# A change to a kernel

A Trainium2 kernel in raw Bass. Each change is traced through the code before it is run; then its result is given, and at the end why.

## The inputs

From the reference program:

~~~python
kernel_name = 'mk_lm_tower_d1_tok_ids512_r4_5c5a82'
~~~

The reference program's inputs, by name, type and shape:

~~~text
x: int32 [16, 512]
L0_tok_W: float32 [128, 50257]
L0_attn_W1: float32 [128, 10]
L0_attn_W2: float32 [10, 128]
L0_ffn_router_w1: float32 [128, 128]
L0_ffn_router_b1: float32 [128]
L0_ffn_router_w2: float32 [8, 128]
L0_ffn_router_b2: float32 [8]
L0_ffn_norm_s_w: float32 [128]
L0_ffn_norm_s_b: float32 [128]
L0_ffn_norm_t_w: float32 [128]
L0_ffn_norm_t_b: float32 [128]
L0_ffn_sp_in_w: float32 [4, 384, 128]
L0_ffn_sp_in_b: float32 [4, 384]
L0_ffn_sp_out_w: float32 [4, 128, 128]
L0_ffn_sp_out_b: float32 [4, 128]
L0_ffn_tq_w: float32 [4, 128, 128]
L0_ffn_tq_b: float32 [4, 128]
L0_ffn_tk_w: float32 [4, 128, 128]
L0_ffn_tk_b: float32 [4, 128]
L0_ffn_tv_w: float32 [4, 128, 128]
L0_ffn_tv_b: float32 [4, 128]
L0_ffn_tp_w: float32 [4, 128, 128]
L0_ffn_tp_b: float32 [4, 128]
L0_ffn_cross_in_w: float32 [384, 128]
L0_ffn_cross_in_b: float32 [384]
L0_ffn_cross_out_w: float32 [128, 128]
L0_ffn_cross_out_b: float32 [128]
L0_ffn_norm_mlp_w: float32 [128]
L0_ffn_norm_mlp_b: float32 [128]
L0_ffn_mlp_w1: float32 [512, 128]
L0_ffn_mlp_b1: float32 [512]
L0_ffn_mlp_w2: float32 [128, 512]
L0_ffn_mlp_b2: float32 [128]
~~~

## The kernel

This version passes the check below. Parts that the changes do not touch are left out, as marked.

~~~python
from contextlib import ExitStack
import concourse.bass as bass
from concourse import mybir
ALU = mybir.AluOpType
ACT = mybir.ActivationFunctionType
AX_X = mybir.AxisListType.X
F32 = mybir.dt.float32
BF16 = mybir.dt.bfloat16
I32 = mybir.dt.int32
U32 = mybir.dt.uint32
P = 128
B, T = 16, 512
NB = T // P
H, HD = 8, 16
K = 4
F = 4 * P
NPART = 3
Q_PARTS = (0, 0, 0, 1, 1, 2)
K_PARTS = (0, 1, 2, 0, 1, 0)
NPROD = len(Q_PARTS)
RA = NPROD * HD
RB = RA + NPART
# ... lines 23 to 26 left out
NEG = -1e30
# ... lines 28 to 39 left out
TILES = H * NB
RL, RC = 3, 3
# ... lines 42 to 50 left out
def exists(b):
    return not isinstance(b, int) or 0 <= b < B
# ... lines 53 to 59 left out
def desk_use(name, b):
    if name[0] in "qkv" and name[1] == "S" and isinstance(b, int) and b == 0:
# ... lines 62 to 68 left out
def unit_no(kind, b):
    if kind == "C":
        return 3 * B - 1 if isinstance(b, int) and b == B - 1 else 3 * b + 4
    if isinstance(b, int) and b == 0:
        return "ST".index(kind)
    return 3 * b - 1 + "ST".index(kind)
def ring_place(kind, b, n, ring):
    steady = {"S": -1, "T": 0, "C": 4}
    u = unit_no(kind, b) if isinstance(b, int) else steady[kind] % 3
    assert 3 * TILES % ring == 0
    return (TILES * u + n) % ring
def at_least(eng, sem, value):
    if not isinstance(value, int) or value > 0:
        eng.wait_ge(sem, value)
def program(nc, x_ids, table, w12, router_w1, router_b1, router_w2, router_b2, norms, s_in, s_out, t_in, t_out,
            c_in, c_out, c_bias, mlp_w1, mlp_b1, mlp_w2, mlp_b2, out):
    out_v = out.rearrange("b (n p) d -> b p n d", p=P)
    with ExitStack() as ctx:
        ident = ctx.enter_context(nc.sbuf_tensor("ident", [P, P], F32))
        low = ctx.enter_context(nc.sbuf_tensor("low", [P, 1], F32))
        high = ctx.enter_context(nc.sbuf_tensor("high", [P, 1], F32))
        eps_t = ctx.enter_context(nc.sbuf_tensor("eps_t", [P, NB], F32))
        minus_half = ctx.enter_context(nc.sbuf_tensor("minus_half", [P, NB], F32))
        norm_cols = ctx.enter_context(nc.sbuf_tensor("norm_cols", [P, 6], F32))
        expert = ctx.enter_context(nc.sbuf_tensor("expert", [1, 2 * B], I32))
        X = ctx.enter_context(nc.sbuf_tensor("X", [P, B * NB, P + 2], F32))
        xhatT = ctx.enter_context(nc.sbuf_tensor("xhatT", [P, B, T], F32))
        psum = ctx.enter_context(nc.psum_tensor("psum", [P, 8, 512], F32))
        scrap = ctx.enter_context(nc.sbuf_tensor("scrap", [1, 1], F32))
        shared = (scrap, ident, low, high, eps_t, minus_half, norm_cols, expert, X, xhatT, psum)
# ... lines 99 to 117 left out
def embed_and_mix(nc, shared, x_ids, table, w12, router_w1, router_b1, router_w2, router_b2, norms, out_v):
    scrap, ident, low, high, eps_t, minus_half, norm_cols, expert, X, xhatT, psum = shared
    with ExitStack() as ctx:
        def sb(name, shape, dt=F32):
            return ctx.enter_context(nc.sbuf_tensor(name, shape, dt))
        def sem(name):
            return ctx.enter_context(nc.semaphore(name))
# ... lines 125 to 147 left out
        parts = sb("parts", [64, NPART, B, T], BF16)
        qsd = sb("qsd", [P, B, T], BF16)
        ksd = sb("ksd", [P, B, T], BF16)
        mx = sb("mx", [P, B * NB])
# ... lines 152 to 154 left out
        probs = sb("probs", [P, 2, NB, T])
# ... lines 156 to 164 left out
        rem = xhatT[0:64, :, :]
        loaded = sem("loaded")
        consts = sem("consts")
# ... lines 168 to 177 left out
        scored = sem("scored")
        reduced = sem("reduced")
# ... lines 180 to 182 left out
        logits_in = sem("logits_in")
        exped = sem("exped")
# ... lines 185 to 203 left out
        with nc.Block() as block:
            @block.sync
            def _(sp):
# ... lines 207 to 213 left out
                def stack(pair):
# ... lines 215 to 217 left out
                    for g in range(NPROD):
                        sp.dma_start(qsd[HD * g:HD * g + HD, both, :], parts[0:HD, Q_PARTS[g], both, :])\
                            .then_inc(stacked, 16)
                        sp.dma_start(ksd[HD * g:HD * g + HD, both, :], parts[32:32 + HD, K_PARTS[g], both, :])\
# ... lines 222 to 225 left out
                for half in range(2):
                    sp.wait_ge(neg_step, 5 * half + 5)
                    for k in range(NPART):
                        sp.dma_start(qsd[RA + k:RA + k + 1, B // 2 * half:B // 2 * half + B // 2, :]
# ... lines 230 to 240 left out
            def _(pool):
                nc.gpsimd.memset(ident[:], 0.0)
# ... lines 243 to 245 left out
                nc.gpsimd.iota(place[:], pattern=[[1, K]], base=-K, channel_multiplier=0,
                               allow_small_or_imprecise_dtypes=True).then_inc(consts, 1)
                pool.wait_ge(consts, 1)
                nc.gpsimd.affine_select(out=ident[:], in_=ident[:], compare_op=ALU.not_equal, fill=1.0, base=0,
                                        pattern=[[-1, P]], channel_multiplier=1).then_inc(consts, 1)
# ... lines 251 to 259 left out
                def low_part(b):
                    pool.wait_ge(lr_mid, b + 1)
                    nc.gpsimd.tensor_tensor(parts[:, 2, b, :], rem[:, b, :], parts[:, 1, b, :], ALU.subtract)\
                        .then_inc(lr_lo, 1)
                for b in range(B + LO_LAG):
                    if exists(b):
                        fetch(b)
                    if exists(b - LO_LAG):
                        low_part(b - LO_LAG)
                def root(stats, var, done, number, mv, vare, rstd, used=None):
                    pool.wait_ge(stats, number + 1)
                    at_least(pool, done, number)
                    nc.gpsimd.tensor_tensor(vare[:], mv[:, :, 1], eps_t[:], ALU.add).then_inc(var, 1)
# ... lines 273 to 283 left out
            def _(dve):
# ... lines 285 to 293 left out
                def normalise(to, source, mv, rstd, done):
                    for n in range(NB):
                        last = nc.vector.tensor_scalar(to(n), source(n), mv[:, n, 0:1], rstd[:, n:n + 1],
                                                       ALU.subtract, ALU.mult)
                    last.then_inc(done, 1)
                nc.vector.memset(X[:, :, P:P + 1], 1.0)
                nc.vector.memset(ksd[RA:RA + 32, :, :], 1.0)
                dve.wait_ge(consts, 2)
                nc.vector.tensor_reduce(high[:], ident[:].rearrange("p (j r) -> p j r", r=32)[:, :, HD:32],
                                        mybir.AxisListType.XY, ALU.add).then_inc(halves, 1)
                dve.wait_ge(halves, 1)
                nc.vector.tensor_scalar(low[:], high[:], -1.0, 1.0, ALU.mult, ALU.add)
                def negate(half):
                    dve.wait_ge(max_turned, half + 1)
                    nc.vector.tensor_scalar(ng[:, half, :], psum[0:B * NB // 2, MAXIMA, 0:P], -1.0, None, ALU.mult)\
# ... lines 309 to 312 left out
                    nc.vector.tensor_tensor(ng_r[:, half, :], ng[:, half, :], ng_p[:, half, 0, :], ALU.subtract)\
# ... lines 314 to 317 left out
                    nc.vector.tensor_tensor(ng_p[:, half, 2, :], ng_r[:, half, :], ng_p[:, half, 1, :], ALU.subtract)\
                        .then_inc(neg_step, 1)
                def first_norm(b, odd):
# ... lines 321 to 326 left out
                    if exists(b - MAX_LAG):
                        for k in range(2):
                            dve.wait_ge(scored, 2 * (b - MAX_LAG) + k + 1)
                            nc.vector.tensor_reduce(mx[:, bass.ds(NB * (b - MAX_LAG) + 2 * k, 2)],
                                                    psum[:, 2 * k:2 * k + 2, :], AX_X, ALU.max).then_inc(reduced, 1)
# ... lines 332 to 339 left out
                    if exists(b - 1):
                        dve.wait_ge(lr_hi, b)
                        nc.vector.tensor_tensor(rem[:, bass.ds(b - 1, 1), :].rearrange("p o t -> p (o t)"),
                                                psum[0:64, LR, :],
                                                parts[:, 0, bass.ds(b - 1, 1), :].rearrange("p o t -> p (o t)"),
                                                ALU.subtract).then_inc(lr_rem, 1)
                halves_of_pairs(dve, first_norm, (MAX_LAG + 1) // 2, B // 2, (B + MAX_LAG + 1) // 2)
                negate(1)
                def second_norms(b, odd):
                    if exists(b):
                        dve.wait_ge(summed, b + 1)
                        sums = psum[:, 4:6, :].rearrange("p a (c e) -> p a c e", c=2)
# ... lines 352 to 354 left out
                        for n in range(NB):
                            last = nc.vector.scalar_tensor_tensor(
                                out=tokens(h, b, n), in0=sums[:, n // 2, n % 2, 0:P], scalar=rsum[:, n:n + 1],
                                in1=tokens(h, b, n), op0=ALU.mult, op1=ALU.add)
# ... lines 359 to 379 left out
                nc.vector.tensor_copy(pooled[:], psum[:, POOLED, 0:B]).then_inc(r_dve, 1)
                dve.wait_ge(r_pe, 2)
                nc.vector.tensor_tensor(rl[:], psum[0:B, 1, 0:2 * K], rb2[:], ALU.add).then_inc(r_dve, 1)
                dve.wait_ge(r_dve, 2)
                nc.vector.tensor_reduce(rsc[:, 0:1], rl[:], AX_X, ALU.max).then_inc(r_dve, 1)
# ... lines 385 to 391 left out
                nc.vector.tensor_reduce(rsc[:, 4:6], rl[:].rearrange("b (a k) -> b a k", a=2), AX_X, ALU.max)\
                    .then_inc(r_dve, 1)
                dve.wait_ge(r_dve, 7)
                for a in range(2):
                    last = nc.vector.scalar_tensor_tensor(out=rpen[:, K * a:K * a + K], in0=rl[:, K * a:K * a + K],
                                                          scalar=rsc[:, 4 + a:5 + a], in1=place[:],
                                                          op0=ALU.is_ge, op1=ALU.mult)
                last.then_inc(r_dve, 1)
                dve.wait_ge(r_dve, 8)
                nc.vector.tensor_reduce(rid[:], rpen[:].rearrange("b (a k) -> b a k", a=2), AX_X, ALU.min)\
                    .then_inc(r_dve, 1)
                dve.wait_ge(r_dve, 9)
                nc.vector.tensor_scalar(rid_i[:], rid[:], float(K), float(K - 1), ALU.add, ALU.min).then_inc(r_dve, 1)
            @block.scalar
            def _(act):
                def factors(b, odd):
# ... lines 408 to 411 left out
                    if exists(b - 1):
                        act.wait_ge(lr_ready, b)
                        nc.scalar.activation(parts[:, 0, bass.ds(b - 1, 1), :].rearrange("p o t -> p (o t)"),
                                             psum[0:64, LR, :], ACT.Copy).then_inc(lr_hi, 1)
                    if exists(b - 2):
                        act.wait_ge(lr_rem, b - 1)
                        nc.scalar.activation(parts[:, 1, bass.ds(b - 2, 1), :], rem[:, bass.ds(b - 2, 1), :], ACT.Copy)\
                            .then_inc(lr_mid, 1)
                    if exists(b):
                        act.wait_ge(turned1, b + 1)
                        at_least(act, lr_ready, b)
                        nc.scalar.activation(xT[:], psum[:, TURN, :], ACT.Copy).then_inc(xT_ready, 1)
# ... lines 424 to 427 left out
                def soften(b, odd):
                    act.wait_ge(logits_in, b + 1)
                    at_least(act, summed, b - 1)
                    nc.scalar.activation(probs[:, odd, :, :], psum[:, 0:4, :], ACT.Exp, scale=SCALE_D).then_inc(exped, 1)
                def keep(b, odd):
# ... lines 433 to 436 left out
                    nc.scalar.activation(xhatT[:, bass.ds(b, 1), :].rearrange("p o t -> p (o t)"),
                                         psum[:, TURN, :], ACT.Copy).then_inc(xhatT_kept, 1)
# ... lines 439 to 455 left out
                nc.scalar.activation(rh[:], psum[:, 0, 0:B], ACT.Gelu, bias=rb1[:]).then_inc(r_act, 1)
# ... lines 457 to 459 left out
            def _(pe):
                pe.wait_ge(consts, 2)
                pe.wait_ge(loaded, 16 * LOADS)
                def turn_maxima(half):
                    pe.wait_ge(reduced, B * half + B)
                    at_least(pe, neg_step, 5 * half)
                    nc.tensor.transpose(psum[0:B * NB // 2, MAXIMA, 0:P],
                                        mx[:, B * NB // 2 * half:B * NB // 2 * (half + 1)], ident[:])\
                        .then_inc(max_turned, 1)
                def factors(b, odd):
                    if isinstance(b, int) and b == HALF_AT:
                        turn_maxima(0)
                    if exists(b - SCORE_LAG):
                        c = b - SCORE_LAG
                        pe.wait_ge(stacked, 16 * 2 * NPROD * (pair_of(c, odd) + 1))
                        for n in range(NB):
                            if n % 2 == 0:
                                at_least(pe, reduced, 2 * c - 1 + n // 2)
                            last = nc.tensor.matmul(
                                psum[:, n, :], qsd[0:RA, bass.ds(c, 1), P * n:P * n + P].rearrange("p o t -> p (o t)"),
                                ksd[0:RA, bass.ds(c, 1), :].rearrange("p o t -> p (o t)"), start=True, stop=True)
                            if n % 2 == 1:
                                last.then_inc(scored, 1)
                    if exists(b):
                        pe.wait_ge(normed1, b + 1)
                        at_least(pe, xT_ready, b)
                        for n in range(NB):
                            last = nc.tensor.transpose(psum[:, TURN, P * n:P * n + P], xs[:, odd, n, :], ident[:])
                        last.then_inc(turned1, 1)
                    if exists(b):
                        pe.wait_ge(xT_ready, b + 1)
                        at_least(pe, lr_rem, b)
                        nc.tensor.matmul(psum[0:64, LR, :], w12_t[:], xT[:], start=True, stop=True).then_inc(lr_ready, 1)
                halves_of_pairs(pe, factors, (SCORE_LAG + 1) // 2 + 1, B // 2, (B + SCORE_LAG + 1) // 2)
                turn_maxima(1)
                def logits(b):
                    at_least(pe, exped, b)
                    for n in range(NB):
                        last = nc.tensor.matmul(
                            psum[:, n, :], ksd[0:RB, bass.ds(b, 1), P * n:P * n + P].rearrange("p o t -> p (o t)"),
                            qsd[0:RB, bass.ds(b, 1), :].rearrange("p o t -> p (o t)"), start=True, stop=True)
                    last.then_inc(logits_in, 1)
                def mix(b, odd):
                    pe.wait_ge(exped, b + 1)
                    at_least(pe, h2_ready, b)
                    for n in range(NB):
                        for s in range(NB):
                            last = nc.tensor.matmul(
                                psum[:, 4 + n // 2, 256 * (n % 2):256 * (n % 2) + P + 1],
                                probs[:, odd, s, P * n:P * n + P],
# ... lines 510 to 512 left out
                def turn(b, odd):
                    pe.wait_ge(x_ready, b + 1)
                    for n in range(NB):
                        last = nc.tensor.matmul(psum[:, POOLED, bass.ds(b, 1)], xs[:, odd, n, :], mean_col[:],
# ... lines 517 to 520 left out
                    for n in range(NB):
                        last = nc.tensor.transpose(psum[:, TURN, P * n:P * n + P], xh[:, n, :], ident[:])
# ... lines 523 to 534 left out
                pe.wait_ge(neg_step, 6)
                logits(0)
                halves_of_pairs(pe, mix_and_turn, 3, B // 2 - 1, B // 2 + 2)
                pe.wait_ge(r_dve, 1)
                pe.wait_ge(exped, B)
                nc.tensor.matmul(psum[:, 0, 0:B], rw1[:], pooled[:], start=True, stop=True).then_inc(r_pe, 1)
                pe.wait_ge(r_act, 1)
                nc.tensor.matmul(psum[0:B, 1, 0:2 * K], rh[:], rw2[:], start=True, stop=True).then_inc(r_pe, 1)
def attend(nc, shared, s_in, s_out, t_in, t_out, c_in, c_out, c_bias):
    scrap, ident, low, high, eps_t, minus_half, norm_cols, expert, X, xhatT, psum = shared
    with ExitStack() as ctx:
        def sb(name, shape, dt=F32):
            return ctx.enter_context(nc.sbuf_tensor(name, shape, dt))
# ... lines 548 to 556 stand in the diff
        qs = {k: sb(f"qs_{k}", [P, H, T], BF16) for k in KINDS}
        ks = {k: sb(f"ks_{k}", [P, H, T], BF16) for k in KINDS}
        va = {k: sb(f"va_{k}", [P, NB, GQ, 4, 32]) for k in KINDS}
        mx = {k: sb(f"mx_{k}", [P, TILES]) for k in KINDS}
        xn = sb("xn", [P, T])
        xt = sb("xt", [P, T])
        scaled = sb("scaled", [P, T])
        xres = sb("xres", [P, T])
        s_outT = sb("s_outT", [P, T])
        t_outT = sb("t_outT", [P, T])
        f32 = [sb(f"f32_{c}", [P, T]) for c in "qk"]
        rem = [sb(f"rem_{c}", [P, T]) for c in "qk"]
        parts = [sb(f"parts_{c}", [P, NPART, T], BF16) for c in "qk"]
        ng = sb("ng2", [TILES, P])
        ng_r = sb("ng2_r", [TILES, P])
        ng_p = sb("ng2_p", [TILES, NPART, P], BF16)
        probs = sb("probs2", [P, 2, 4, T])
# ... lines 574 to 581 left out
        consts = sem("consts2")
        ones_in = sem("ones_in")
        w_fixed = sem("w_fixed")
        win_in = {k: sem(f"win_in_{k}") for k in "ST"}
        wout_in = {k: sem(f"wout_in_{k}") for k in "ST"}
        scaled_in = sem("scaled_in")
        affine_done = sem("affine_done")
        desk_full = sem("desk_full")
        desk_free = sem("desk_free")
        hi_done, rem_done, mid_done, lo_done = (sem(n) for n in ("hi_done", "rem_done", "mid_done", "lo_done"))
        v_ready = {k: sem(f"v_ready_{k}") for k in KINDS}
        stack_in = {k: sem(f"stack_in_{k}") for k in KINDS}
        rows_in = {k: sem(f"rows_in_{k}") for k in KINDS}
        scored = sem("scored2")
        reduced = sem("reduced2")
# ... lines 597 to 602 stand in the diff
        s_merged, u_merged = sem("s_merged"), sem("u_merged")
        swapped = sem("swapped")
        logged = sem("logged")
        recip = sem("recip2")
        o_ready = sem("o_ready")
        x_biased = sem("x_biased")
        LOGITS, SUMS, DESK_BANK = RL, RL + RC, RL + RC + 1
        desk = psum[:, DESK_BANK, :]
        sums = psum[:, SUMS, :]
        def affine_no(i, slot):
            if isinstance(i, int) and i == B:
                return 3 * (B - 1) + 2
            return 3 * i + 1 + slot if not isinstance(i, int) or i else 1 + slot
# ... lines 616 to 621 left out
        def units(i, slot):
            return ((("T", i), ("S", i), ("C", i - 2), ("T", i - 1)),
                    (("C", i - 1), ("T", i), ("S", i), ("C", i - 2)),
                    (("S", i + 1), ("C", i - 1), ("T", i), ("S", i)))[slot]
        def before(kind, b):
            if kind == "T":
                return "S", b
# ... lines 629 to 633 left out
        def first_key(kind, tile):
            return P * (tile // 4 % NB) if kind == "T" else 0
        def whole_loop(eng, slot_program):
            for i in range(STEADY[0]):
                for slot in range(3):
                    slot_program(i, slot)
            nc.disable_value_cache = True
            with eng.Fori(STEADY[0], STEADY[1]) as i:
                for slot in range(3):
                    slot_program(i, slot)
            nc.disable_value_cache = False
            for i in range(STEADY[1], LAST):
                for slot in range(3):
                    slot_program(i, slot)
        with nc.Block() as block:
            @block.sync
            def _(sp):
# ... lines 651 to 657 left out
                def stack(kind, b):
                    if exists(b):
                        if not isinstance(b, int) or b >= 1:
                            sp.wait_ge(logits_in, TILES * (unit_no(kind, b - 1) + 1))
                        for c, (tile, order) in enumerate(((qs[kind], Q_PARTS), (ks[kind], K_PARTS))):
                            sp.wait_ge(lo_done, 2 * unit_no(kind, b) + c + 1)
                            sp.wait_ge(mid_done, 2 * unit_no(kind, b) + c + 1)
                            for g in range(NPROD):
                                sp.dma_start(tile[HD * g:HD * g + HD, :, :],
                                             parts[c][:, order[g], :]).then_inc(stack_in[kind], 16)
                def slot_program(i, slot):
                    (kn, bn), _, (kb, bb), _ = units(i, slot)
                    if exists(bb):
                        sp.wait_ge(neg_step, 5 * (unit_no(kb, bb) + 1))
                        for k in range(NPART):
                            sp.dma_start(qs[kb][RA + k:RA + k + 1, :, :].rearrange("o h (n t) -> o (h n) t", t=P),
                                         ng_p[:, k, :]).then_inc(rows_in[kb], 16)
                    if slot == 0:
                        weights("S", i + 1, w_in["S"], s_in, win_in["S"], "vS")
                    if slot == 1:
                        weights("T", i + 1, w_in["T"], t_in, win_in["T"], "vT")
                        weights("S", i, w_out["S"], s_out, wout_in["S"], "oS")
                        weights("T", i, w_out["T"], t_out, wout_in["T"], "oT")
                    stack(kn, bn)
                weights("S", 0, w_in["S"], s_in, win_in["S"], "vS")
                weights("T", 0, w_in["T"], t_in, win_in["T"], "vT")
                for tile, source in ((w_in["C"], c_in), (w_out["C"], c_out), (ob, c_bias)):
                    sp.dma_start(tile[:], source).then_inc(w_fixed, 16)
                stack("S", 0)
                whole_loop(sp, slot_program)
            @block.gpsimd
            def _(pool):
                def affine(to, b, norm, name):
                    number = input_no(name, b)
                    at_least(pool, affine_done, number)
                    w, s = (norm_cols[:, c:c + 1].broadcast_to([P, T]) for c in (2 * norm, 2 * norm + 1))
                    nc.gpsimd.tensor_tensor(scaled[:], xhatT[:, bass.ds(b, 1), :].rearrange("p o t -> p (o t)"), w,
# ... lines 695 to 722 stand in the diff
                        affine(xres, i - 1, 1, "xres")
                    if slot == 1 and exists(i - 2):
# ... lines 725 to 730 stand in the diff
                        pool.wait_ge(u_merged, u + 1)
# ... lines 732 to 768 stand in the diff
                    nc.vector.tensor_scalar(ng[:], desk[0:TILES, 0:P], -1.0, None, ALU.mult).then_inc(desk_free, 1)
                    dve.wait_ge(desk_free, desk_use("m" + kind, b) + 1)
                    if before(kind, b):
                        pk, pb = before(kind, b)
                        dve.wait_ge(rows_in[pk], 16 * NPART * (pb + 1))
                    nc.vector.tensor_copy(ng_p[:, 0, :], ng[:]).then_inc(neg_step, 1)
                    dve.wait_ge(neg_step, 5 * u + 1)
                    nc.vector.tensor_tensor(ng_r[:], ng[:], ng_p[:, 0, :], ALU.subtract).then_inc(neg_step, 1)
                    dve.wait_ge(neg_step, 5 * u + 2)
                    nc.vector.tensor_copy(ng_p[:, 1, :], ng_r[:]).then_inc(neg_step, 1)
                    dve.wait_ge(neg_step, 5 * u + 3)
                    nc.vector.tensor_tensor(ng_p[:, 2, :], ng_r[:], ng_p[:, 1, :], ALU.subtract).then_inc(neg_step, 2)
                def values(kind, b):
# ... lines 782 to 784 left out
                    if not isinstance(b, int) or b >= 1:
                        dve.wait_ge(summed, 8 * (unit_no(kind, b - 1) + 1))
                    for g in range(GQ):
                        last = nc.vector.tensor_tensor(
# ... lines 789 to 791 left out
                            .unsqueeze(1).broadcast_to([P, NB, 4, HD]), ALU.add)
# ... lines 793 to 796 left out
                def swap(kind, b):
                    u = unit_no(kind, b)
# ... lines 799 to 803 left out
                def slot_program(i, slot):
                    (kn, bn), (ka, ba), (kb, bb), (ko, bo) = units(i, slot)
                    for n in range(TILES):
                        if exists(ba):
                            reduce(ka, ba, n)
                        if n == NEGATE_AT and exists(bb):
                            negate(kb, bb)
                        if n == VALUES_AT:
                            values(kn, bn)
                        if exists(bo):
                            if n == SWAP_AT:
                                swap(ko, bo)
                            if n == KEEP_AT and ko == "T":
                                at = desk_use("oT", bo)
                                dve.wait_ge(desk_full, at + 1)
                                dve.wait_ge(affine_done, input_no("xres", bo) + 1)
                                if not isinstance(bo, int) or bo >= 1:
                                    dve.wait_ge(desk_full, desk_use("vC", bo - 1) + 1)
                                nc.vector.scalar_tensor_tensor(out=t_outT[:], in0=desk, scalar=w_out["T"][:, O_B:O_B + 1],
                                                               in1=xres[:], op0=ALU.add, op1=ALU.add)\
                                    .then_inc(desk_free, 1)
                            if n == KEEP_AT and ko == "C":
                                dve.wait_ge(desk_full, desk_use("oC", bo) + 1)
                                dve.wait_ge(x_biased, bo + 1)
                                xb = X[:, bass.ds(NB * bo, NB), 0:P]
# ... lines 829 to 834 stand in the diff
                        last = nc.vector.memset(ks[k][RA:P, :, :], 1.0)
                last.then_inc(consts, 1)
                whole_loop(dve, slot_program)
            @block.scalar
            def _(act):
                def project(kind, b, c):
                    if not exists(b):
                        return
                    n = 2 * unit_no(kind, b) + c
                    act.wait_ge(desk_full, desk_use("qk"[c] + kind, b) + 1)
                    at_least(act, rem_done, n - 1)
                    nc.scalar.activation(f32[c][:], desk, ACT.Identity, bias=w_in[kind][:, W_BQ + c:W_BQ + c + 1])\
                        .then_inc(desk_free, 1)
# ... lines 848 to 851 left out
                    nc.scalar.activation(parts[c][:, 0, :], f32[c][:], ACT.Copy).then_inc(hi_done, 1)
                def middle(kind, b, c):
                    if not exists(b):
                        return
                    act.wait_ge(rem_done, 2 * unit_no(kind, b) + c + 1)
                    nc.scalar.activation(parts[c][:, 1, :], rem[c][:], ACT.Copy).then_inc(mid_done, 1)
                def exponential(kind, b, n):
                    u = unit_no(kind, b)
                    t0 = first_key(kind, n)
                    act.wait_ge(logits_in, TILES * u + n + 1)
                    if n % 4 == 0:
                        at_least(act, summed, 8 * u + n // 4 - 1)
                    nc.scalar.activation(probs[:, n // 4 % 2, n % 4, t0:T], psum[:, LOGITS + ring_place(kind, b, n, RC), t0:T], ACT.Exp,
                                         scale=SCALE).then_inc(exped, 1)
                def second_group(kind, b):
                    u = unit_no(kind, b)
# ... lines 868 to 871 left out
                def reciprocal(kind, b):
                    u = unit_no(kind, b)
# ... lines 874 to 878 left out
                def slot_program(i, slot):
                    (kn, bn), _, (kb, bb), (ko, bo) = units(i, slot)
                    for n in range(TILES):
                        if n == GROUP_2_AT and exists(bo):
                            second_group(ko, bo)
                        if n == RECIP_AT and exists(bo):
                            reciprocal(ko, bo)
                        for c in range(2):
                            if n == HIGH_AT[c]:
                                project(kn, bn, c)
                            if n == MIDDLE_AT[c]:
                                middle(kn, bn, c)
                        if n == GROUP_1_AT and exists(bb):
                            u = unit_no(kb, bb)
# ... lines 893 to 897 left out
                        if n == KEEP_AT and ko == "S" and exists(bo):
                            act.wait_ge(desk_full, desk_use("oS", bo) + 1)
                            if not isinstance(bo, int) or bo >= 1:
                                act.wait_ge(desk_full, desk_use("qC", bo - 1) + 1)
                            nc.scalar.activation(s_outT[:], desk, ACT.Identity, bias=w_out["S"][:, O_B:O_B + 1])\
                                .then_inc(desk_free, 1)
                        if n < LAG and exists(bo):
                            exponential(ko, bo, TILES - LAG + n)
                        if n >= LAG and exists(bb):
                            exponential(kb, bb, n - LAG)
# ... lines 908 to 910 left out
                project("S", 0, 0)
                project("S", 0, 1)
                middle("S", 0, 0)
                middle("S", 0, 1)
                whole_loop(act, slot_program)
            @block.tensor
            def _(pe):
                def project(kind, b, c, part):
                    if not exists(b):
                        return
                    source = {"S": xn, "T": xt, "C": t_outT if c else s_outT}[kind]
                    use = desk_use("qkv"[c] + kind, b)
                    if part == 0:
# ... lines 924 to 927 left out
                        elif c == 0:
                            pe.wait_ge(win_in[kind], 16 * b + 16)
                            pe.wait_ge(affine_done, input_no({"S": "xn", "T": "xt"}[kind], b) + 1)
                    width = T // PROJECT_PARTS[c]
                    at = slice(width * part, width * part + width)
                    if c < 2:
                        last = nc.tensor.matmul(desk[:, at], w_in[kind][:, P * c:P * c + P], source[:, at],
                                                start=True, stop=True)
                    else:
                        for n in range(width // P * part, width // P * (part + 1)):
                            last = nc.tensor.matmul(desk[:, P * n:P * n + P], source[:, P * n:P * n + P],
                                                    w_in[kind][:, W_V:W_V + P], start=True, stop=True)
                    if part == PROJECT_PARTS[c] - 1:
                        last.then_inc(desk_full, 1)
                def score(kind, b, n):
                    u = unit_no(kind, b)
                    if n == 0:
                        pe.wait_ge(stack_in[kind], 16 * 2 * NPROD * (b + 1))
# ... lines 946 to 957 stand in the diff
                        pe.wait_ge(rows_in[kind], 16 * NPART * (b + 1))
# ... lines 959 to 974 stand in the diff
                        at_least(pe, high_out, u)
                    if q == NB:
                        pe.wait_ge(low_out, u + 1)
                    t0 = first_key(kind, 4 * q)
                    for j in range(4):
                        last = nc.tensor.matmul(sums[32 * j:32 * j + 32, t0:T], va[kind][:, s, g, j, :],
                                                probs[:, q % 2, j, t0:T], start=(s == 0),
                                                stop=(kind == "T" or s == NB - 1), skip_group_check=(kind == "T"))
                    last.then_inc(summed, 1)
                def output(kind, b, part):
                    u = unit_no(kind, b)
                    if part == 0:
                        pe.wait_ge(o_ready, u + 1)
# ... lines 988 to 1001 left out
                def slot_program(i, slot):
                    (kn, bn), (ka, ba), (kb, bb), (ko, bo) = units(i, slot)
                    for n in range(TILES):
                        if exists(ba):
                            score(ka, ba, n)
                        if n == TURN_AT and exists(bb):
                            pe.wait_ge(reduced, TILES * (unit_no(kb, bb) + 1))
                            at_least(pe, desk_free, desk_use("m" + kb, bb))
                            nc.tensor.transpose(desk[0:TILES, 0:P], mx[kb][:], ident[:]).then_inc(desk_full, 1)
                        for c in range(3):
                            if 0 <= n - PROJECT_AT[c] < PROJECT_PARTS[c]:
                                project(kn, bn, c, n - PROJECT_AT[c])
                        if n < LAG and exists(bo):
                            logits(ko, bo, TILES - LAG + n)
                        if n >= LAG and exists(bb):
                            logits(kb, bb, n - LAG)
                        if n % 4 == WEIGH_AT:
                            q = (n - LAG) // 4 - 1
                            if q < 0 and exists(bo):
                                weigh(ko, bo, q + 8)
                            if q >= 0 and exists(bb):
                                weigh(kb, bb, q)
                        if 0 <= n - OUTPUT_AT < OUTPUT_PARTS and exists(bo):
                            output(ko, bo, n - OUTPUT_AT)
                for c in range(3):
# ... lines 1027 to 1033 stand in the diff
    scrap, ident, low, high, eps_t, minus_half, norm_cols, expert, X, xhatT, psum = shared
    with ExitStack() as ctx:
        def sb(name, shape, dt=F32):
            return ctx.enter_context(nc.sbuf_tensor(name, shape, dt))
        def sem(name):
            return ctx.enter_context(nc.semaphore(name))
        w1 = sb("w1", [P, F])
        b1 = sb("b1", [P, F // P])
        w2 = sb("w2", [P, F // P, P])
        b2 = sb("b2", [P, P])
        six = sb("six3", [P, NB, 6])
        mv = sb("mv3", [P, NB, 2])
        vare = sb("vare3", [P, NB])
        rstd = sb("rstd3_t", [P, NB])
# ... lines 1048 to 1051 left out
        base = sb("base", [P, NB, P])
# ... lines 1053 to 1062 left out
        with nc.Block() as block:
            @block.sync
            def _(sp):
# ... lines 1066 to 1087 left out
            def _(pool):
                def sequence(b, odd):
                    if exists(b):
                        pool.wait_ge(stats, b + 1)
                        nc.gpsimd.tensor_tensor(vare[:], mv[:, :, 1], eps_t[:], ALU.add).then_inc(var, 1)
                        pool.wait_ge(var, b + 1)
                        nc.gpsimd.tensor_tensor(rstd[:], vare[:], minus_half[:], ALU.pow).then_inc(root, 1)
                    if exists(b - 4):
# ... lines 1096 to 1100 left out
                        nc.gpsimd.tensor_tensor(base[:], h2[:, odd, :, :], X[:, bass.ds(NB * c, NB), 0:P], ALU.add)\
                            .then_inc(base_a, 1)
                        pool.wait_ge(base_a, c + 1)
                        nc.gpsimd.tensor_tensor(base[:], base[:], b2[:].unsqueeze(1).broadcast_to([P, NB, P]), ALU.add)\
# ... lines 1105 to 1107 left out
            def _(dve):
# ... lines 1109 to 1117 left out
                def normalise(b, odd):
# ... lines 1119 to 1121 left out
                    for n in range(NB):
                        last = nc.vector.tensor_scalar(xs[:, odd, n, :], tokens(X, b, n), mv[:, n, 0:1], rstd[:, n:n + 1],
                                                       ALU.subtract, ALU.mult)
                    last.then_inc(normed, 1)
                def finish(b, odd):
# ... lines 1127 to 1129 left out
                    nc.vector.tensor_tensor(y[:, odd, :, :], base[:], psum[:, DOWN[odd], :]
                                            .rearrange("p (n d) -> p n d", n=NB), ALU.add).then_inc(y_ready, 1)
                def scale_shift(b, odd):
                    dve.wait_ge(turned, b + 1)
                    at_least(dve, up_done, F // P * (b - 1))
                    nc.vector.tensor_scalar(hT[:, odd, :], psum[:, TURN[odd], :], norm_cols[:, 4:5], norm_cols[:, 5:6],
                                            ALU.mult, ALU.add).then_inc(hT_ready, 1)
# ... lines 1137 to 1148 left out
            def _(act):
# ... lines 1150 to 1153 left out
                def gelu(b, odd):
                    at_least(act, down_done, b - 1)
                    for f in range(F // P):
                        act.wait_ge(up_done, F // P * b + f + 1)
                        nc.scalar.activation(gT[:, odd, f, :], psum[:, 1 + f, :], ACT.Gelu, bias=b1[:, f:f + 1])\
# ... lines 1159 to 1161 left out
            def _(pe):
                pe.wait_ge(loaded, 64)
                def turn(b, odd):
                    pe.wait_ge(normed, b + 1)
                    at_least(pe, hT_ready, b - 1)
                    for n in range(NB):
                        last = nc.tensor.transpose(psum[:, TURN[odd], P * n:P * n + P], xs[:, odd, n, :], ident[:])
                    last.then_inc(turned, 1)
                def up(b, odd):
                    pe.wait_ge(hT_ready, b + 1)
                    for f in range(F // P):
                        at_least(pe, gelu_done, F // P * (b - 1) + f + 1)
                        nc.tensor.matmul(psum[:, 1 + f, :], w1[:, P * f:P * f + P], hT[:, odd, :], start=True, stop=True)\
                            .then_inc(up_done, 1)
                def down(b, odd):
                    pe.wait_ge(gelu_done, F // P * b + F // P)
                    at_least(pe, y_ready, b - 1)
                    for n in range(NB):
                        for f in range(F // P):
                            last = nc.tensor.matmul(psum[:, DOWN[odd], P * n:P * n + P], gT[:, odd, f, P * n:P * n + P],
# ... lines 1182 to 1191 left out
def kernel(**inputs):
# ... lines 1193 to 1198 left out
    def columns(*parts):
        return np.concatenate([p if p.ndim == 2 else p[:, None] for p in parts], axis=1)
# ... lines 1201 to 1240 left out
~~~

## The check

Each version is built for the chip and then run in the instruction-level simulator with its race detector on. The run must end, and the outputs must be finite and agree with the reference within bounds. A version can fail by a data race, a semaphore race, a deadlock, NaN or inf, wrong values, a read of memory that it has not written, or a refusal by the build. The simulator fills memory that was never written with NaN and refuses most reads of bytes that still belong to an earlier tile.

## Change 1, to the kernel above

~~~diff
--- before.py
+++ after.py
@@ -548,9 +548,8 @@
         def sem(name):
             return ctx.enter_context(nc.semaphore(name))
         KINDS = "STC"
-        ident_bf = sb("ident_bf", [P, P], BF16)
-        mask_row = sb("mask_row", [P, P], BF16)
-        mask_col = sb("mask_col", [P, P], BF16)
+        causal = sb("causal", [P, T])
+        masked = sb("masked", [P, RL, T])
         w_in = {k: sb(f"w_in_{k}", [P, IN_COLS]) for k in KINDS}
         w_out = {k: sb(f"w_out_{k}", [P, OUT_COLS]) for k in KINDS}
         ob = sb("ob", [P, P])
@@ -597,6 +596,8 @@
         neg_step = sem("neg_step2")
         logits_in = sem("logits_in2")
         exped = sem("exped2")
+        cut = sem("cut")
+        cut_seen, scored_seen = sem("cut_seen"), sem("scored_seen")
         summed = sem("summed2")
         low_out = sem("low_out")
         high_out = sem("high_out")
@@ -695,28 +696,46 @@
                                             ALU.mult).then_inc(scaled_in, 1)
                     pool.wait_ge(scaled_in, number + 1)
                     nc.gpsimd.tensor_tensor(to[:], scaled[:], s, ALU.add).then_inc(affine_done, 1)
-                def split(kind, b):
+                def remainder(kind, b, c):
                     if not exists(b):
                         return
-                    for c in range(2):
-                        n = 2 * unit_no(kind, b) + c
-                        pool.wait_ge(hi_done, n + 1)
-                        at_least(pool, mid_done, n - 1)
-                        nc.gpsimd.tensor_tensor(rem[c][:], f32[c][:], parts[c][:, 0, :], ALU.subtract)\
-                            .then_inc(rem_done, 1)
-                    for c in range(2):
-                        pool.wait_ge(mid_done, 2 * unit_no(kind, b) + c + 1)
-                        nc.gpsimd.tensor_tensor(parts[c][:, 2, :], rem[c][:], parts[c][:, 1, :], ALU.subtract)\
-                            .then_inc(lo_done, 1)
+                    n = 2 * unit_no(kind, b) + c
+                    pool.wait_ge(hi_done, n + 1)
+                    at_least(pool, mid_done, n - 1)
+                    nc.gpsimd.tensor_tensor(rem[c][:], f32[c][:], parts[c][:, 0, :], ALU.subtract)\
+                        .then_inc(rem_done, 1)
+                def low_part(kind, b, c):
+                    if not exists(b):
+                        return
+                    pool.wait_ge(mid_done, 2 * unit_no(kind, b) + c + 1)
+                    nc.gpsimd.tensor_tensor(parts[c][:, 2, :], rem[c][:], parts[c][:, 1, :], ALU.subtract)\
+                        .then_inc(lo_done, 1)
+                def cut_future(kind, b, q):
+                    if kind != "T" or not exists(b):
+                        return
+                    pool.wait_ge(exped, TILES * unit_no("T", b) + 4 * q + 4)
+                    pool.sem_inc(cut_seen, 1)
+                    t0 = first_key("T", 4 * q)
+                    diagonal = probs[:, q % 2, :, t0:t0 + P]
+                    nc.gpsimd.affine_select(out=diagonal, in_=diagonal, compare_op=ALU.is_ge, fill=0.0, base=0,
+                                            pattern=[[0, 4], [1, P]], channel_multiplier=-1).then_inc(cut, 1)
                 def slot_program(i, slot):
-                    (kn, bn), _, _, (ko, bo) = units(i, slot)
-                    split(kn, bn)
+                    (kn, bn), _, (kb, bb), (ko, bo) = units(i, slot)
+                    cut_future(ko, bo, 5)
+                    cut_future(ko, bo, 6)
+                    remainder(kn, bn, 0)
+                    cut_future(ko, bo, 7)
+                    remainder(kn, bn, 1)
+                    low_part(kn, bn, 0)
+                    cut_future(kb, bb, 0)
+                    low_part(kn, bn, 1)
                     if exists(bo):
                         u = unit_no(ko, bo)
                         pool.wait_ge(high_out, u + 1)
                         pool.wait_ge(low_out, u + 1)
                         nc.gpsimd.tensor_tensor(s_all[:], s_all[:], s_high[:], ALU.add).then_inc(s_merged, 1)
                         nc.gpsimd.tensor_tensor(u_all[:], u_all[:], u_high[:], ALU.add).then_inc(u_merged, 1)
+                    cut_future(kb, bb, 1)
                     if slot == 0 and exists(i - 1):
                         if not isinstance(i, int) or i >= 2:
                             pool.wait_ge(desk_free, desk_use("oT", i - 2) + 1)
@@ -725,6 +744,7 @@
                         xb = X[:, bass.ds(NB * (i - 2), NB), 0:P]
                         nc.gpsimd.tensor_tensor(xb, xb, ob[:].unsqueeze(1).broadcast_to([P, NB, P]), ALU.add)\
                             .then_inc(x_biased, 1)
+                    cut_future(kb, bb, 2)
                     if exists(bo):
                         u = unit_no(ko, bo)
                         pool.wait_ge(recip, u + 1)
@@ -732,37 +752,43 @@
                         at_least(pool, desk_full, (desk_use("o" + before(ko, bo)[0], before(ko, bo)[1]) + 1)
                                  if before(ko, bo) else 0)
                         nc.gpsimd.tensor_tensor(oT[:], u_all[:], s_recip[:], ALU.mult).then_inc(o_ready, 1)
+                    cut_future(kb, bb, 3)
+                    cut_future(kb, bb, 4)
                     if slot == 1 and exists(i + 1):
                         pool.wait_ge(desk_full, desk_use("vS", i) + 1)
                         affine(xn, i + 1, 0, "xn")
-                    if slot == 2 and exists(i + 1):
                         pool.wait_ge(desk_full, desk_use("vT", i) + 1)
                         affine(xt, i + 1, 1, "xt")
                 affine(xn, 0, 0, "xn")
-                nc.gpsimd.memset(mask_row[:], 0.0)
-                nc.gpsimd.memset(mask_col[:], 0.0)
+                nc.gpsimd.memset(causal[:], 0.0)
                 for k in KINDS:
                     last = nc.gpsimd.memset(va[k][:], 1.0)
                 last.then_inc(ones_in, 1)
-                split("S", 0)
+                for c in range(2):
+                    remainder("S", 0, c)
+                for c in range(2):
+                    low_part("S", 0, c)
                 pool.wait_ge(ones_in, 1)
-                nc.gpsimd.affine_select(out=mask_row[:], in_=mask_row[:], compare_op=ALU.is_ge, fill=NEG, base=0,
-                                        pattern=[[-1, P]], channel_multiplier=1).then_inc(consts, 1)
-                nc.gpsimd.affine_select(out=mask_col[:], in_=mask_col[:], compare_op=ALU.is_ge, fill=NEG, base=0,
-                                        pattern=[[1, P]], channel_multiplier=-1).then_inc(consts, 1)
+                nc.gpsimd.affine_select(out=causal[:, T - P:T], in_=causal[:, T - P:T], compare_op=ALU.is_ge, fill=NEG,
+                                        base=0, pattern=[[-1, P]], channel_multiplier=1).then_inc(consts, 1)
                 affine(xt, 0, 1, "xt")
                 pool.wait_ge(w_fixed, 48)
                 whole_loop(pool, slot_program)
             @block.vector
             def _(dve):
                 nc.vector.memset(ks["S"][RA:P, :, :], 1.0)
-                nc.vector.tensor_copy(ident_bf[:], ident[:])
                 def reduce(kind, b, n):
                     u = unit_no(kind, b)
                     dve.wait_ge(scored, TILES * u + n + 1)
-                    last_key = P * (n % NB + 1) if kind == "T" else T
-                    nc.vector.tensor_reduce(mx[kind][:, n:n + 1], psum[:, ring_place(kind, b, n, RL), 0:last_key], AX_X, ALU.max)\
-                        .then_inc(reduced, 1)
+                    tile = psum[:, ring_place(kind, b, n, RL), :]
+                    if kind == "T":
+                        dve.sem_inc(scored_seen, 1)
+                        last_key = P * (n % NB + 1)
+                        nc.vector.tensor_tensor_reduce(masked[:, n % RL, 0:last_key], tile[:, 0:last_key],
+                                                       causal[:, T - last_key:T], 1.0, NEG, ALU.add, ALU.max,
+                                                       mx[kind][:, n:n + 1]).then_inc(reduced, 1)
+                    else:
+                        nc.vector.tensor_reduce(mx[kind][:, n:n + 1], tile, AX_X, ALU.max).then_inc(reduced, 1)
                 def negate(kind, b):
                     u = unit_no(kind, b)
                     dve.wait_ge(desk_full, desk_use("m" + kind, b) + 1)
@@ -829,6 +855,7 @@
                                 nc.vector.tensor_tensor(xb, xb, desk.rearrange("p (n d) -> p n d", n=NB), ALU.add)\
                                     .then_inc(desk_free, 1)
                 dve.wait_ge(ones_in, 1)
+                dve.wait_ge(consts, 1)
                 values("S", 0)
                 for k in KINDS:
                     if k != "S":
@@ -946,12 +973,8 @@
                     at_least(pe, reduced, TILES * u + n - RL + 1)
                     hd, tb = n // NB, n % NB
                     keys = P * (tb + 1) if kind == "T" else T
-                    last = nc.tensor.matmul(psum[:, ring_place(kind, b, n, RL), 0:keys], qs[kind][0:RA, hd, P * tb:P * tb + P],
-                                            ks[kind][0:RA, hd, 0:keys], start=True, stop=True)
-                    if kind == "T":
-                        last = nc.tensor.matmul(psum[:, ring_place(kind, b, n, RL), P * tb:keys], ident_bf[:], mask_row[:],
-                                                start=False, stop=True, skip_group_check=True)
-                    last.then_inc(scored, 1)
+                    nc.tensor.matmul(psum[:, ring_place(kind, b, n, RL), 0:keys], qs[kind][0:RA, hd, P * tb:P * tb + P],
+                                     ks[kind][0:RA, hd, 0:keys], start=True, stop=True).then_inc(scored, 1)
                 def logits(kind, b, n):
                     u = unit_no(kind, b)
                     if n == 0:
@@ -959,16 +982,15 @@
                     at_least(pe, exped, TILES * u + n - RC + 1)
                     hd, s, t0 = n // 16 * 4 + n % 4, n // 4 % NB, first_key(kind, n)
                     bank = LOGITS + ring_place(kind, b, n, RC)
-                    last = nc.tensor.matmul(psum[:, bank, t0:T], ks[kind][0:RB, hd, P * s:P * s + P],
-                                            qs[kind][0:RB, hd, t0:T], start=True, stop=True)
-                    if kind == "T":
-                        last = nc.tensor.matmul(psum[:, bank, t0:t0 + P], ident_bf[:], mask_col[:],
-                                                start=False, stop=True, skip_group_check=True)
-                    last.then_inc(logits_in, 1)
+                    nc.tensor.matmul(psum[:, bank, t0:T], ks[kind][0:RB, hd, P * s:P * s + P],
+                                     qs[kind][0:RB, hd, t0:T], start=True, stop=True).then_inc(logits_in, 1)
                 def weigh(kind, b, q):
                     u = unit_no(kind, b)
                     g, s = q // NB, q % NB
-                    pe.wait_ge(exped, TILES * u + 4 * q + 4)
+                    if kind == "T":
+                        pe.wait_ge(cut, 2 * NB * b + q + 1)
+                    else:
+                        pe.wait_ge(exped, TILES * u + 4 * q + 4)
                     if q == 0:
                         pe.wait_ge(v_ready[kind], b + 1)
                         pe.wait_ge(desk_free, desk_use("v" + kind, b) + 1)
@@ -1027,7 +1049,7 @@
                     for part in range(PROJECT_PARTS[c]):
                         project("S", 0, c, part)
                 pe.wait_ge(ones_in, 1)
-                pe.wait_ge(consts, 3)
+                pe.wait_ge(consts, 2)
                 pe.wait_ge(w_fixed, 48)
                 whole_loop(pe, slot_program)
 def feed_forward(nc, shared, mlp_w1, mlp_b1, mlp_w2, mlp_b2, out_v):
~~~

### Trace

1. The diff in order.
   - Allocation: `ident_bf`, `mask_row` and `mask_col` go. `causal` [P, 512] F32 and `masked` [P, 3, 512] F32 come.
   - Semaphores: `cut`, `cut_seen` and `scored_seen` are new.
   - Pool: `split` becomes `remainder` and `low_part`, and `cut_future` masks `probs2` in place.
   - Pool: `xt` is refilled in slot 1 instead of slot 2. The setup builds `causal` and increments `consts` once.
   - Vector: `reduce` for T uses `tensor_tensor_reduce` into `masked` and `mx`. The `ident_bf` copy goes, and a `consts` wait is added.
   - Tensor: the mask matmuls go, `weigh` for T waits on `cut`, and the `consts` wait falls from 3 to 2.

2. Space. Removed are 3 × 256 = 768 bytes per partition, added are 2048 + 6144 = 8192, so growth is 7424. Several allocation lines and `IN_COLS` are left out, so no exact total can be formed. The large printed tensors are `X` 33280, `xhatT` 32768, `qs` and `ks` 49152, `probs2` 16384, `va` about 12288, and about thirteen [P, T] tiles. With an allowance for the hidden lines the sum is near 206000, under the roughly 208 KiB that the Trainium skill's SBUF page calls usable. The hidden lines leave some doubt.

3. Are the `causal` values right? The memset writes 0 everywhere, then `causal[:, T - P:T]` keeps p - j >= 0 and fills NEG elsewhere. For tb = 0, last_key = 128 and the slice is 384:512, only the triangle. For tb = 3, last_key = 512: keys 0..383 get 0 and 384..511 the triangle. Key j <= query p is kept, as `mask_row` did.

4. Who orders these writes before the first read? The memset precedes `ones_in`, Pool waits for `ones_in`, then the select increments `consts`. The vector engine runs `dve.wait_ge(consts, 1)` before its own increment on the last `ks` memset, so only Pool can meet that wait. The total is Pool 1 + vector 1 = 2, the tensor engine's new value.

5. Does that vector wait close a cycle? Pool reaches the select after `low_part("S", 0, 1)`, which needs `mid_done`, hence `project` and `middle` on the scalar engine and the q and k projections on the tensor engine. Those do not depend on `values("S", 0)`, which consumes the later v projection. No cycle shows.

6. `masked` reuse. Tile n writes slot n % 3. Tile 3 rewrites slot 0, and its score waited for `reduced` >= 32u + 3 - 3 + 1 = 32u + 1, which means tile 0 is reduced. The vector engine then waits on `scored` for tile 3, so the two writes are ordered through the tensor engine. At n = 31 the wait is 32u + 29, which covers tile 28. Other kinds run between two T units. Nobody else reads `masked`.

7. Operands. `tensor_tensor_reduce` takes one PSUM input (`tile`) and one SBUF input (`causal`), all starting at partition 0, which suits the rule of at most one PSUM tensor input. With scale 1.0, initial value NEG, add and then max, the result in `mx` is the causal maximum. `affine_select` on Pool touches only SBUF. The builder's argument order cannot be read off here.

8. `cut_future` geometry. `probs2` has keys on partitions. For q = 2, t0 = 256 and columns 256..383 of slot 0 hold the diagonal block of four heads. Pattern [[0, 4], [1, P]] with multiplier -1 keeps t - p >= 0, so query >= key. For q = 5, t0 = 128. Columns past t0 + 128 are entirely past the keys, and `weigh` reads only t0:T. The values are right.

9. Does the unmasked `exp` produce infinity? A future logit may exceed the causal maximum, so `exp` may pass 1. The select replaces rather than multiplies, so nothing carries over to the sums. Overflow in fp32 needs a scaled excess near 88. With normalised tokens and HD = 16 that looks remote, though the weights are not printed.

10. Counts on `cut`. T b is `kb` in slot 2 of i = b (q = 0..4) and `ko` in slot 0 of i = b + 1 (q = 5..7). Pool's order is therefore 0..7, one increment each. For b = 0, q = 0 `weigh` waits for 1; b = 7, q = 5 needs 62; b = 15, q = 7 needs 128 = 16 × 8. The totals agree.

11. Write order on `probs2`. The cut for q waits for `exped` >= 32u + 4q + 4, and only the scalar engine increments it. The scalar engine's rewrite of that slot, group q + 2, waits for `summed` >= 8u + q + 1, after `weigh` q, after the cut. Group q + 1 uses the other slot. The chain is closed by `pe.wait_ge(cut, 2 * NB * b + q + 1)`.

12. Pool order in slot 2: cut 0, `low_part` 1, merge, cut 1, cut 2, oT, cut 3, cut 4. Can the merge wait for a `weigh` that waits for a later cut? It needs `high_out` and `low_out` of S. `weigh(kb, 0)` already waits on `high_out` to reuse the sums bank, so those follow from S alone. Before cut 3 Pool needs `recip`, hence `swap` and the scalar engine at `RECIP_AT`. `weigh` 3 comes around n = LAG + 16. The constants are left out, so only an early `RECIP_AT` and `SWAP_AT` are assumed.

13. Slot 0: cut 5, cut 6, remainder 0, cut 7, remainder 1. The scalar engine's `middle(kn, bn, 0)` waits on `rem_done`. If `MIDDLE_AT[0]` came before the exponentials of group 6 (n = LAG - 8..LAG - 5), a deadlock would follow; likewise `MIDDLE_AT[1]` against group 7. These constants are left out. The interleaving matches a schedule in which they come later, and nothing printed contradicts it.

14. `xt` move. `affine(xt, i + 1)` now waits for `desk_full` of vT i in slot 1. T i is projected in slot 0, so that use is over. The order of affine calls stays xres, xn, xt, xres, so the `input_no` numbering still holds.

15. `cut_seen` and `scored_seen` are incremented and never waited on in the printed lines, so they can break no order. `ident_bf` and the masks have no remaining printed reader.

16. Weighing. Data order, mask values and counts all close. The riskiest new access is Pool's in-place write to `probs2`, closed by the `cut` wait in `weigh`. What remains is a deadlock that hinges on hidden slot constants, then a builder refusal or the space total. A pass is the likelier forecast.

Verdict before the run: it passes the check (chance of passing: 77 in 100).

### Result

The version passed the check. It also gave the right result on a Trainium2 chip.

## Why change 1 passed

A near version failed with a data race:

~~~text
RaceCondition: Single-core race (core 0)
WRITE(masked) without proper synchronization with prior op WRITE(masked) which is DVE instruction #842, but this WRITE is only synchronized with DVE instructions through #840.
Prior Instruction I-3924 : DVE TENSOR_TENSOR_REDUCE_ADD_MAX out=[dt.float32@masked_set:[[1024, 128], [1, 384]], dt.float32@mx_T_set+2:[[32, 128], [1, 1]]] in=[dt.float32@psum_set+512:[[4096, 128], [1, 384]], dt.float32@causal_set+128:[[512, 128], [1, 384]], -1000000000000000000000000000000, 1] isa_opcode=174 verify=True op_name=TENSOR_TENSOR_REDUCE_ADD_MAX rd1_en=True subdim=0 shape=CustomDveShape.TTSS imm2=0.0 row=1 perf_max=0 stateful=False 
[cut]
~~~

From that version to this one:

~~~diff
--- before.py
+++ after.py
@@ -550,5 +550,5 @@
         KINDS = "STC"
         causal = sb("causal", [P, T])
-        masked = sb("masked", [P, 2, T])
+        masked = sb("masked", [P, RL, T])
         w_in = {k: sb(f"w_in_{k}", [P, IN_COLS]) for k in KINDS}
         w_out = {k: sb(f"w_out_{k}", [P, OUT_COLS]) for k in KINDS}
@@ -785,5 +785,5 @@
                         dve.sem_inc(scored_seen, 1)
                         last_key = P * (n % NB + 1)
-                        nc.vector.tensor_tensor_reduce(masked[:, n % 2, 0:last_key], tile[:, 0:last_key],
+                        nc.vector.tensor_tensor_reduce(masked[:, n % RL, 0:last_key], tile[:, 0:last_key],
                                                        causal[:, T - last_key:T], 1.0, NEG, ALU.add, ALU.max,
                                                        mx[kind][:, n:n + 1]).then_inc(reduced, 1)
~~~

The place that could most easily break is the scratch tensor `masked`, which each T-unit `reduce` overwrites and no printed line reads. Successive vector writes to one slot still need an ordering. The chain that holds for every tile comes from the score ring: `at_least(pe, reduced, TILES * u + n - RL + 1)` before the score of tile n, then `dve.wait_ge(scored, TILES * u + n + 1)` before its reduction. That chain reaches back exactly RL = 3 tiles.

With `n % RL` in a `[P, RL, T]` tensor, tile n rewrites the slot of tile n - 3, which is covered. The near version used `n % 2`, so tile n rewrote the slot of tile n - 2. Its message fits: the prior write #842 covers 384 elements at `masked` offset 0 with `mx_T_set+2`, which is tile 2. The next writer of that slot is likely tile 4, although the message does not name it. Tile 4's score waits for `reduced` >= 32u + 2, so only tiles 0 and 1 are known complete, in line with "only synchronized with DVE instructions through #840".

The deciding rule comes from the message, with the counts from the code: two writes to the same bytes on one vector queue need a semaphore chain or an explicit drain between them. Since nothing printed reads `masked`, the near version's overwrite would probably do no harm on a chip; that is not run.

The trace in hindsight. Step 6 decided it: tile 3's score waits for `reduced` >= 32u + 1, and at n = 31 for 32u + 29, which covers tile 28. The near version's message confirms that this three-tile reach is what matters.

Step 2's total, step 9's view of overflow, the builder's acceptance in step 7 and the slot constants in steps 12 and 13 rested on left-out lines or a guess. The pass settles that the version fits, builds, gives finite outputs on these inputs and does not deadlock. The chip run gave the right result too.

To carry over. When a change adds a rotating scratch buffer, even one that is never read, compare its slot count with how many tiles back the existing waits reach: here the score ring's RL = 3 orders a rewrite three tiles later, but not two.
